# A change to a kernel

A Trainium2 kernel in raw Bass. Each change is traced through the code before it is run; then its result is given, and at the end why.

## The inputs

From the reference program:

~~~python
kernel_name = 'mk_perceiver_d1_seqx_r4_77a807'
~~~

The reference program's inputs, by name, type and shape:

~~~text
x: float32 [64, 32, 256]
ctx_768: float32 [64, 257, 192]
mask_1x1xSxS2_bk0: bool [1, 1, 32, 257]
L0_xattn_ln_gamma: float32 [256]
L0_xattn_ln_beta: float32 [256]
L0_xattn_Wq: float32 [256, 1024]
L0_xattn_Wkv: float32 [192, 2048]
L0_xattn_Wo: float32 [1024, 256]
L0_xattn_bo: float32 [256]
L0_attn_ln_gamma: float32 [256]
L0_attn_ln_beta: float32 [256]
L0_attn_W_qkv: float32 [256, 768]
L0_attn_b_qkv: float32 [768]
L0_attn_W_proj: float32 [256, 256]
L0_attn_b_proj: float32 [256]
L0_ffn_W_r: float32 [256, 256]
L0_ffn_W_k: float32 [256, 256]
L0_ffn_W_v: float32 [256, 256]
L0_ffn_mu_r: float32 [256]
L0_ffn_mu_k: float32 [256]
~~~

## The kernel

This version passes the check below. Parts that the changes do not touch are left out, as marked.

~~~python
from contextlib import ExitStack
import concourse.bass as bass
from concourse import mybir
ALU = mybir.AluOpType
ACT = mybir.ActivationFunctionType
AX = mybir.AxisListType
F32 = mybir.dt.float32
F32R = mybir.dt.float32r
I32 = mybir.dt.int32
U8 = mybir.dt.uint8
P = 128
NB, NQ, DM = 64, 32, 256
NK, DC = 257, 192
NKF = 256
NH, DH = 16, 64
SH, SD = 16, 16
GB = 8
NG = NB // GB
TOK = GB * NQ
XT_TILES = TOK // P
HT = 4
NT = NH // HT
NPAIR = NH // 2
NCTX = 4
EPS = 1e-5
BIG = 3.0e38
MASKED = 1.0e30
EXP_MAX = -87.0
RSQRT_SEED = float(0x5F3759DF)
NEWTON = 3
QK = [("main", 0), ("tail", 0), ("main", 1), ("main", 2), ("tail", 1), ("main", 3)]
N_QK = 2 * len(QK)
FIRST_USE = {0: 10, 3: 12}
PE_ORDER = (
    "S0:0 S1:0 CT:1 OT0 S2:0 S3:0 OT1 LV0 S0:1 P0:0 CT:2 LV1 WO0 XT S1:1 WO1 S2:1 S3:1 P1:0 CT:3 Q0 S0:2 AC:0 T2 S1:2 "
    "P0:1 QT S2:2 S3:2 KT P1:1 S0:3 VR S1:3 AC:1 SC0 P0:2 S2:3 S3:3 P1:2 CT:4 Q1 SC1 AC:2 S0:4 S1:4 P0:3 S2:4 PT0 Q2 CT:5 "
    "PT1 P1:3 S3:4 PV AC:3 T4 CT:6 S0:5 P0:4 PJ S1:5 S2:5 Q3 P1:4 S3:5 CT:7 S0:6 AC:4 T3 S1:6 S2:6 P0:5 S3:6 S0:7 FR P1:5 "
    "S1:7 S2:7 FK AC:5 S3:7 P0:6 FV P1:6 K0 K2 AC:6 P0:7 K4 P1:7 K6 LT K8 AC:7 CT:0 K10").split()
ACT_ORDER = (
    "CU:0 S0:0 OT0 S1:0 CT:1 S2:0 OT1 LV0 CU:1 P0:0 S3:0 CT:2 LV1 XT S0:1 U0:0 S1:1 S2:1 P1:0 U1:0 CT:3 Q0 T2 S3:1 S0:2 "
    "P0:1 QT S1:2 CU:2 U0:1 KT S2:2 P1:1 AC:0 U1:1 S3:2 P0:2 S0:3 S1:3 U0:2 CU:3 CT:4 P1:2 E0 AC:1 U1:2 Q1 S2:3 S3:3 E1 "
    "S0:4 CU:4 P0:3 AC:2 PT0 S1:4 U0:3 PT1 P1:3 U1:3 S2:4 Q2 CT:5 PV T4 CT:6 S3:4 P0:4 AC:3 S0:5 U0:4 S1:5 S2:5 P1:4 CU:5 "
    "U1:4 CT:7 S3:5 Q3 S0:6 T3 M0 CU:6 S1:6 S2:6 P0:5 AC:4 S3:6 U0:5 P1:5 U1:5 EZ S0:7 FK S1:7 S2:7 AC:5 P0:6 U0:6 S3:7 "
    "CU:7 P1:6 K0 U1:6 K1 K2 K3 P0:7 AC:6 K4 K5 U0:7 P1:7 K6 K7 U1:7 K8 K9 CT:0 K10 K11 AC:7").split()
DVE_ORDER = (
    "S0:0 A0 S1:0 A1 R0:0 CL:0 CT:1 S2:0 S3:0 A2 S0:1 CL:1 A3 A4 R1:0 WO0 S1:1 CT:2 R0:1 WO1 B0 S2:1 B1 B2 B3 B4 S3:1 "
    "CT:3 R1:1 S0:2 S1:2 AC:0 S2:2 S3:2 R0:2 KM0 KM1 VR S0:3 S1:3 R1:2 CL:2 AC:1 SC0 KM2 KM3 R0:3 S2:3 CT:4 S3:3 SM0 SC1 "
    "S0:4 R1:3 SM1 S1:4 AC:2 R0:4 CL:3 CL:4 S2:4 CT:5 S3:4 S0:5 AC:3 CT:6 R1:4 PJ S1:5 C0 S2:5 C1 R0:5 C2 C3 S3:5 C4 S0:6 "
    "CT:7 AC:4 S1:6 S2:6 R1:5 M1 S3:6 CL:5 S0:7 R0:6 FR CL:6 S1:7 R1:6 S2:7 SG AC:5 R0:7 S3:7 FV K0 CL:7 K1 R1:7 K2 K3 "
    "AC:6 K4 K5 LT K6 K7 K8 K9 CT:0 AC:7 K10 K11").split()
POOL_ORDER = (
    "CT:1 N0:0 CT:2 XB N1:0 L0:0 L1:0 N0:1 N1:1 CT:3 L0:1 N0:2 L1:1 N1:2 L0:2 X1 L1:2 CT:4 N0:3 W0 N1:3 W1 N0:4 L0:3 CT:5 "
    "L1:3 N1:4 CT:6 L0:4 L1:4 N0:5 CT:7 N1:5 N0:6 L0:5 L1:5 KA LX N1:6 L0:6 N0:7 L1:6 YO N1:7 CT:0 L0:7 L1:7").split()
PE_CLOSING = (
    "OT0 OT1 WO0 WO1 T2 KT QT SC0 VR SC1 PT0 PT1 PV T4 PJ T3 FR FK FV").split()
ACT_CLOSING = (
    "OT0 OT1 T2 KT QT E0 E1 PT0 PT1 PV T4 T3 M0 EZ FK").split()
DVE_CLOSING = (
    "WO0 WO1 B0 B1 B2 B3 B4 KM0 KM1 SC0 KM2 KM3 VR SC1 SM0 SM1 PJ C0 C1 C2 C3 C4 M1 FR SG FV").split()
POOL_CLOSING = (
    "XB X1 W0 W1 KA YO").split()
SETUP = "WK0 Q0 WK1 F0 Q1 WK2 F1 Q2 WK3 F2 Q3".split()
SETUP_TRANSPOSES = [name for name in SETUP if name[0] != "Q"]
POST_NAMES = ("OT0", "OT1", "WO0", "WO1", "T2", "QT", "KT", "VR", "SC0", "SC1", "PT0", "PT1", "PV", "T4",
              "PJ", "T3", "FR", "FK", "FV")
PRE = ("XT", "Q0", "Q1", "Q2", "Q3")
FOR_PRE = PRE + ("A0", "A1", "A2", "A3", "A4") + tuple(f"K{n}" for n in range(N_QK))
OF_BATCH = ("CU", "CL", "U0", "U1", "L0", "L1", "CT", "S0", "S1", "S2", "S3", "R0", "R1", "N0", "N1", "P0", "P1", "AC")
ONCE = ("LV0", "LV1")
OF_GROUP = ("LX", "LT")
AUX = [f"CT{name[3:]}" if name[:2] == "CT" else "LT" for name in PE_ORDER if name[:2] in ("CT", "LT")]
AUX = ["CT0"] + [name for name in AUX if name != "CT0"]
CLOSING_NEEDS = {"WO0": ("OT0", "OT1"), "QT": ("T2",), "KT": ("T2",), "VR": ("T2",), "SC0": ("QT",), "PV": ("PT0", "PT1", "VR"), "T4": ("PV",),
                 "PJ": ("T4",)}
DVE_POST = ("WO0", "WO1", "VR", "SC0", "SC1", "PJ", "FR", "FV")
LOWER_ON_DVE = ("CL",)
LN_LINKS = 5 + 3 * NEWTON
def perceiver_layer(nc, x, ctx_in, mask, g1, be1, Wq, Wkv, Wo, bo, g2, be2, Wqkv, bqkv, Wproj, bproj,
                    Wr, Wk, Wv, mur, muk, out):
    with ExitStack() as es:
        def sb(name, shape, dt=F32):
            return es.enter_context(nc.sbuf_tensor(name, shape, dt))
        def sem(name):
            return es.enter_context(nc.semaphore(name))
        def psum(name):
            return es.enter_context(nc.psum_tensor(name, [P, 512], F32))
        wq = sb("wq", [P, 2, NH * DH])
        nwk = sb("nwk", [P, NPAIR, P])
# ... lines 89 to 98 left out
        G1, B1, G2, B2, MUR, MUK, MUR1, MUK1 = range(8)
# ... lines 100 to 111 left out
        cx_in = [sb(f"cx_in{r}", [P, 2, 256]) for r in range(NCTX)]
# ... lines 113 to 116 left out
        qk_t = sb("qk_t", [P, GB, NH * NQ], F32R)
        sm = sb("sm", [P, 2, NK])
        nmx = sb("nmx", [P, 2, NT])
        ssum = sb("ssum", [P, 2, NT])
        rsum = sb("rsum", [P, 2, NT])
        pr = [sb(f"pr{r}", [P, NT, NK]) for r in range(2)]
        prT = sb("prT", [P, 2, NH * NQ])
        prT_h = sb("prT_h", [P, 2, NH * NQ], F32R)
        prT_l = sb("prT_l", [P, 2, NH * NQ], F32R)
        c_h = [sb(f"c_h{r}", [P, 2, P], F32R) for r in range(2)]
        c_l = [sb(f"c_l{r}", [P, 2, P], F32R) for r in range(2)]
        lastp = sb("lastp", [P, NT, GB])
        spread = sb("spread", [P, GB, NQ])
        lvc = sb("lvc", [P, NG, DH])
        lv = sb("lv", [P, 4, 2, DH])
        acm = sb("acm", [P, NH, TOK])
        act_ = sb("act_", [P, NPAIR, TOK])
        xn = sb("xn", [P, 2, DM])
        xnT = sb("xnT", [P, 2, TOK])
        qT = sb("qT", [P, NPAIR, TOK])
# ... lines 137 to 171 left out
        probT, ac_main, ac_tail, aux, pre, post = (psum(n) for n in ("probT", "ac_main", "ac_tail", "aux", "pre", "post"))
        qk_banks = [(score[0], score[1]), (pre, post)]
        OT_BANKS = {"OT0": (post, pre), "OT1": (aux, ac_main)}
        CLOSING_BANKS = [ac_tail, probT, score[0], score[1], post, pre, aux, ac_main]
# ... lines 176 to 179 left out
        setup_full, setup_copied, left_upper = sem("setup_full"), sem("setup_copied"), sem("left_upper")
        waits_passed = sem("waits_passed")
        x_in, xres_in, stored = sem("x_in"), sem("xres_in"), sem("stored")
        ctx_loaded = [sem(f"ctx_loaded{r}") for r in range(NCTX)]
        lv_ready, col_ready = sem("lv_ready"), sem("col_ready")
        values_full, values_copied, lvc_in = sem("values_full"), sem("values_copied"), sem("lvc_in")
        aux_full, aux_free = sem("aux_full"), sem("aux_free")
        pre_full, pre_free = sem("pre_full"), sem("pre_free")
        post_full = sem("post_full")
        post_copied = {"ScalarE": sem("post_copied_act"), "VectorE": sem("post_copied_dve")}
        qk_full, qk_upper, qk_split, ctx_upper, kM_ready = (sem(n) for n in ("qk_full", "qk_upper", "qk_split", "ctx_upper", "kM_ready"))
        scores_done, scores_masked, exp_done = sem("scores_done"), sem("scores_masked"), sem("exp_done")
        recip_done, probs_ready, lastp_ready = sem("recip_done"), sem("probs_ready"), sem("lastp_ready")
        probT_full, probT_copied = sem("probT_full"), sem("probT_copied")
        prob_upper, prob_lower = sem("prob_upper"), sem("prob_lower")
        c_upper, c_lower = sem("c_upper"), sem("c_lower")
        ac_done, acm_copied, act_copied = sem("ac_done"), sem("acm_copied"), sem("act_copied")
        ln_link = [sem(f"ln_link{n}") for n in range(3)]
        ln_ready = [sem(f"ln_ready{n}") for n in range(3)]
        xb_ready, x1b_ready, smx_ready = sem("xb_ready"), sem("x1b_ready"), sem("smx_ready")
        sexp_done, ssum_done, srecip_done, p2_ready = sem("sexp_done"), sem("ssum_done"), sem("srecip_done"), sem("p2_ready")
        half_mixed, mixed = sem("half_mixed"), sem("mixed")
        ka_ready, er_exp, er_one, r_ready = sem("ka_ready"), sem("er_exp"), sem("er_one"), sem("r_ready")
        y_ready = sem("y_ready")
        x_rows = x.rearrange("b n c -> (b n) c")
        out_rows = out.rearrange("b n c -> (b n) c")
        def token_rows(t, g):
            return t[bass.ds(g * TOK, TOK), :].rearrange("(a p) c -> p a c", p=P)
        def after(eng, s, value):
            if isinstance(value, int) and value <= 0:
                return
            eng.wait_ge(s, value)
        def alone(eng):
            eng.sem_inc(waits_passed)
        def nth(jobs, name, g):
            return g * len(jobs) + list(jobs).index(name) + 1
        def in_order(mine, g):
            order, closing = mine
            return [name for name in (closing if g == NG - 1 else order) if name in POST_NAMES]
        def post_count(mine, name, g):
            jobs = in_order(mine, g)
            return g * len(jobs) + jobs.index(name) + 1
        PE_POST = (PE_ORDER, PE_CLOSING)
        ACT_POST = tuple([name for name in order if name not in DVE_POST] for order in (ACT_ORDER, ACT_CLOSING))
        DVE_POST_JOBS = tuple([name for name in order if name in DVE_POST] for order in (DVE_ORDER, DVE_CLOSING))
        def issued(name, g):
            return post_count(PE_POST, name, g)
        def copied(name, g):
            if g < 0:
                return post_copied["ScalarE"], 0
            if name in DVE_POST:
                return post_copied["VectorE"], post_count(DVE_POST_JOBS, name, g)
            return post_copied["ScalarE"], post_count(ACT_POST, name, g)
        def post_bank(name, g):
            if g == NG - 1:
                return CLOSING_BANKS[closing_place(name) % len(CLOSING_BANKS)]
            return post
        def ot_banks(name, g):
            if g == NG - 1:
                return OT_BANKS[name]
            return post, pre
        def closing_place(name):
            return [n for n in in_order(PE_POST, NG - 1) if n not in OT_BANKS].index(name)
        def closing_before(name):
            n = closing_place(name) - len(CLOSING_BANKS)
            if n >= 0:
                return [x for x in in_order(PE_POST, NG - 1) if x not in OT_BANKS][n]
            return {-4: "OT0", -3: "OT0", -2: "OT1", -1: "OT1"}.get(n)
# ... lines 248 to 256 left out
                        own = g
                    else:
                        own = g + 1 if name in FOR_PRE else g - 1
                    if 0 <= own < NG:
                        yield name, own, int(j) if j else None
            for name in closing:
                yield name, NG - 1, None
        def context_lower(eng, g, j):
            eng.wait_ge(c_upper, g * GB + j + 1)
            eng.tensor_tensor(c_l[j % 2][:], cx_in[j % NCTX][:, :, 0:P], c_h[j % 2][:], ALU.subtract).then_inc(c_lower, 1)
        def prob_lower_part(eng, g, j, half):
            n = 2 * (g * GB + j) + half + 1
            eng.wait_ge(prob_upper, n)
            cut = slice(half * 256, (half + 1) * 256)
            eng.tensor_tensor(prT_l[:, :, cut], prT[:, :, cut], prT_h[:, :, cut], ALU.subtract).then_inc(prob_lower, 1)
        def lower_parts(eng, name, g, j, mine):
            if not mine:
                return
            if name == "CL":
                context_lower(eng, g, j)
            else:
                prob_lower_part(eng, g, j, int(name[1]))
        es.enter_context(nc.allow_non_contiguous_dma(reason="per-channel vectors, one element to a partition"))
        block = es.enter_context(nc.Block())
        N_WEIGHTS, N_STAGED_FFN, N_SMALL, N_SETUP, N_ZEROED = 8, 3, 7, 8, 4
        @block.sync
        def _(sp):
            def load_ctx(b, slot):
                rows = ctx_in[bass.ds(b, 1), 0:NKF, :].rearrange("o (k p) c -> p (o k) c", p=P)
                sp.dma_start(cx_in[slot][:, :, 0:DC], rows).then_inc(ctx_loaded[slot], 16)
                sp.dma_start(cx_in[slot][:, :, DC:256], rows[:, :, P:DC]).then_inc(ctx_loaded[slot], 16)
            def column(v):
                return v.rearrange("(k p) -> p k", p=P)
            sp.dma_start(xn[:], token_rows(x_rows, 0)).then_inc(x_in, 16)
            sp.dma_start(wq[:], Wq.rearrange("(k p) n -> p k n", p=P)).then_inc(wq_in, 16)
            sp.dma_start(wk_main, Wkv[0:P, 0:NH * DH]).then_inc(wk_staged, 16)
            sp.dma_start(wk_tail, Wkv[P:DC, 0:NH * DH]).then_inc(wk_staged, 16)
            sp.dma_start(left_in[:, 0:DC], ctx_in[:, NKF, :]).then_inc(wk_staged, 16)
            sp.dma_start(left_in[:, DC:256], ctx_in[:, NKF, P:DC]).then_inc(wk_staged, 16)
            for n, v in ((G1, g1), (B1, be1), (G2, g2), (B2, be2), (MUR, mur), (MUK, muk)):
                sp.dma_start(cols[:, n, :], column(v)).then_inc(small_in, 16)
# ... lines 298 to 314 left out
            def store(g):
                sp.wait_ge(y_ready, g + 1)
                sp.dma_start(token_rows(out_rows, g), yo[:]).then_inc(stored, 16)
            def load_residual(g):
                after(sp, y_ready, g)
                sp.dma_start(xb[:], token_rows(x_rows, g)).then_inc(xres_in, 16)
            def spread_last_values():
                sp.wait_ge(values_copied, 2)
                for h in range(NH):
                    row = ((h % 4) * 4 + h // 4) * GB
                    sp.dma_start(lvc[row:row + GB], last_values[:, h * DH:(h + 1) * DH]).then_inc(lvc_in, 16)
            def group(g, has_pre, has_post):
                if has_pre:
                    sp.wait_ge(pre_full, nth(PRE, "XT", g))
                    sp.dma_start(xn[:], token_rows(x_rows, g + 1)).then_inc(x_in, 16)
                if has_post:
# ... lines 331 to 344 left out
        def _(pool):
# ... lines 346 to 356 left out
            def columns(b, name):
                after(pool, scores_done, (b - 1) * NT)
                alone(pool)
                r = int(name[2]) % 2
                pool.tensor_copy(cT_h[r][:, :, NKF], left_h[:, :, bass.ds(b, 1)].rearrange("p k o -> p (k o)"))
                pool.tensor_copy(cT_l[r][:, :, NKF], left_l[:, :, bass.ds(b, 1)].rearrange("p k o -> p (k o)")).then_inc(col_ready, 1)
            def spread_values(g):
                if g == 0:
                    pool.wait_ge(lvc_in, 16 * NH)
                after(pool, post_full, issued("OT1", g - 1))
                alone(pool)
                own = keep[:].rearrange("p t e -> p (t e)").unsqueeze(2).broadcast_to([P, 8, DH])
                mine = lvc[:, bass.ds(g, 1), :].broadcast_to([P, 8, DH])
                pool.tensor_tensor(lv[:].rearrange("p t e d -> p (t e) d"), mine, own, ALU.mult).then_inc(lv_ready, 1)
# ... lines 371 to 383 left out
            def job(name, g):
# ... lines 385 to 402 left out
                elif name == "YO":
                    pool.wait_ge(*copied("FV", g))
                    after(pool, stored, 16 * g)
                    pool.tensor_tensor(yo[:], er, x2[:], ALU.add).then_inc(y_ready, 1)
            def run():
                for name, g, j in stream(POOL_ORDER, POOL_CLOSING):
                    if name == "CT":
                        columns(g * GB + j, f"CT{j}")
                    elif name in ("N0", "N1"):
                        normalise(g, j, int(name[1]))
                    elif name == "LX":
                        spread_values(g)
                    elif name in ("CL", "L0", "L1"):
                        lower_parts(pool, name, g, j, name not in LOWER_ON_DVE)
                    else:
                        job(name, g)
# ... lines 419 to 424 left out
        def _(pe):
            def transposes(bank, src):
                for a in range(2):
                    for k in range(2):
                        last = pe.transpose(bank[:, k * TOK + a * P:k * TOK + (a + 1) * P], src[:, a, k * P:(k + 1) * P], ident[:])
                return last
# ... lines 431 to 444 left out
            def qk_job(n, g):
# ... lines 446 to 449 left out
                if d == 0:
                    after(pe, scores_masked, g * GB * NT)
                    pe.wait_ge(pre_free, nth(PRE, "Q3", g))
                if d == 1:
                    after(pe, *copied("FV", g - 2))
                    if g == 1:
                        pe.wait_ge(values_copied, 2)
                if d >= 2:
                    pe.wait_ge(qk_split, g * N_QK + n - 2)
                kind, at = QK[d]
                if kind == "main":
                    for i in range(2):
                        for e in range(2):
                            rows, pair = slice(e * 64, e * 64 + 64), 2 * at + i
                            last = pe.matmul(banks[e][:, i * TOK:(i + 1) * TOK], nwk[rows, pair, :], qT[rows, pair, :], start=True, stop=True)
                            if i == 1:
                                last.then_inc(qk_full, 1)
                else:
                    for u in range(2):
                        for e in range(2):
                            for c in range(2):
                                rows, pair = slice(e * 64, e * 64 + 64), 4 * at + 2 * u + c
                                last = pe.matmul(banks[e][c * 64:c * 64 + 64, u * TOK:(u + 1) * TOK], nwkt[rows, pair, :], qT[rows, pair, :],
                                                 start=True, stop=True)
                            if u == 1:
                                last.then_inc(qk_full, 1)
            def aux_job(name, g):
                after(pe, aux_free, nth(AUX, name, g) - 1)
                if name[:2] == "CT":
                    j = int(name[2])
                    pe.wait_ge(ctx_loaded[j % NCTX], g * 32 * (GB // NCTX) + 32 * (j // NCTX + 1))
                    for m in range(2):
                        for k in range(2):
                            last = pe.transpose(aux[:, k * NKF + m * P:k * NKF + (m + 1) * P],
                                                cx_in[j % NCTX][:, m, k * P:(k + 1) * P], ident[:])
                else:
                    pe.wait_ge(lastp_ready, (g + 1) * GB)
                    last = pe.transpose(aux[0:NT * GB, 0:P], lastp[:].rearrange("p t b -> p (t b)"), ident[:])
                last.then_inc(aux_full, 1)
            def last_row_values(n):
                if n == 1:
                    pe.wait_ge(values_copied, 1)
                for r in range(2):
                    own = post[0:NB, :].rearrange("b (t r x) -> b t r x", r=2, x=P)[:, :, r, :]
                    main = wvn[:, n * 512:(n + 1) * 512].rearrange("p (t r x) -> p t r x", r=2, x=P)[:, :, r, :]
                    pe.matmul(own, left[:, 0, :], main, start=(r == 0), stop=False, skip_group_check=True)
                    last = pe.matmul(own, left[:, 1 + r, :], wvt[:, 2 * n:2 * n + 2, :], start=False, stop=True, skip_group_check=True)
                last.then_inc(values_full, 1)
            def scores(g, j, t):
                n = j * NT + t
                if j == 0 and t in FIRST_USE:
                    pe.wait_ge(qk_split, g * N_QK + FIRST_USE[t])
                if n >= 2:
                    pe.wait_ge(scores_masked, g * GB * NT + n - 1)
                if t == 0:
                    pe.wait_ge(aux_free, nth(AUX, f"CT{j}", g))
                    pe.wait_ge(col_ready, g * GB + j + 1)
                tile = slice(t * P, (t + 1) * P)
# ... lines 508 to 511 left out
                last.then_inc(scores_done, 1)
            def prob_transposes(g, j, half):
                n = 2 * (g * GB + j) + half
                pe.wait_ge(probs_ready, n + 1)
                after(pe, probT_copied, n)
                for m in range(2):
                    for i in range(2):
                        last = pe.transpose(probT[:, m * 256 + i * P:m * 256 + (i + 1) * P],
                                            pr[j % 2][:, 2 * half + i, m * P:(m + 1) * P], ident[:])
                last.then_inc(probT_full, 1)
            def weigh(g, j):
                n = 2 * (g * GB + j) + 2
                after(pe, acm_copied, g * GB + j)
                after(pe, act_copied, g * GB + j)
                pe.wait_ge(probT_copied, n)
                for m in range(2):
                    by_pair = prT[:, m, :].rearrange("p (n r x) -> p n r x", r=2, x=2 * NQ)
                    for r in range(2):
                        pe.matmul(ac_tail[r * 64:r * 64 + 64, 0:TOK], cx_in[j % NCTX][:, m, P:DC], by_pair[:, :, r, :],
                                  start=(m == 0), stop=(m == 1))
                pe.wait_ge(c_lower, g * GB + j + 1)
                pe.wait_ge(prob_upper, n)
                for m in range(2):
                    pe.matmul(ac_main[:], c_h[j % 2][:, m, :], prT_h[:, m, :], start=(m == 0), stop=False)
                    pe.matmul(ac_main[:], c_l[j % 2][:, m, :], prT_h[:, m, :], start=False, stop=False)
                pe.wait_ge(prob_lower, n)
                for m in range(2):
                    last = pe.matmul(ac_main[:], c_h[j % 2][:, m, :], prT_l[:, m, :], start=False, stop=(m == 1))
                last.then_inc(ac_done, 1)
            def post_job(name, g):
                if name not in POST_NAMES:
                    return
                bank = None if name in OT_BANKS else post_bank(name, g)
                order = in_order(PE_POST, g)
                n = order.index(name)
                if g == NG - 1:
                    for need in CLOSING_NEEDS.get(name, ()):
# ... lines 549 to 559 left out
                if name[:2] == "OT":
                    m = int(name[2])
                    banks = ot_banks(name, g)
                    if m == 0:
                        pe.wait_ge(acm_copied, (g + 1) * GB)
                        pe.wait_ge(act_copied, (g + 1) * GB)
                        pe.wait_ge(aux_free, (g + 1) * len(AUX))
                        pe.wait_ge(lv_ready, g + 1)
                        pe.wait_ge(values_copied, 2)
                        pe.wait_ge(qk_split, N_QK * (NG if g >= NG - 2 else g + 2))
                    quads = [(2 * m + i, slice(i * TOK, (i + 1) * TOK)) for i in range(2)]
                    for n, half in quads:
# ... lines 572 to 576 left out
                    for n, half in quads:
                        for r in range(2):
                            rows = slice(r * 64, r * 64 + 64)
                            for e in range(2):
                                pe.matmul(banks[r][e * 64:e * 64 + 64, half], wvt[rows, n, e * DH:(e + 1) * DH], act_[rows, 2 * n + e, :],
                                          start=False, stop=False, skip_group_check=True)
                    for n, half in quads:
                        for r in range(2):
                            rows = slice(r * 64, r * 64 + 64)
                            last = pe.matmul(banks[r][:, half], lv[rows, n].rearrange("p e d -> p (e d)"),
                                             spread[rows].rearrange("p b q -> p (b q)"), start=False, stop=True, skip_group_check=True)
                elif name[:2] == "WO":
                    a = int(name[2])
                    for k in range(NPAIR):
                        last = pe.matmul(bank[:, 0:DM], qT[:, k, a * P:(a + 1) * P], wo[:, k, :],
                                         start=(k == 0), stop=(k == NPAIR - 1))
                elif name == "T2":
                    pe.wait_ge(ln_ready[1], g + 1)
                    last = transposes(bank, hn)
                elif name in ("QT", "KT"):
# ... lines 597 to 713 left out
        def _(act):
            def pre_job(name, g):
                act.wait_ge(pre_full, nth(PRE, name, g))
                if name == "XT":
                    for k in range(2):
                        last = act.activation(xnT[:, k, :], pre[:, k * TOK:(k + 1) * TOK], ACT.Identity,
                                              bias=cols[:, B1, k:k + 1], scale=cols[:, G1, k:k + 1])
                else:
                    n = int(name[1])
                    last = act.activation(qT[:, 2 * n:2 * n + 2, :].rearrange("p n t -> p (n t)"), pre[:], ACT.Copy)
                last.then_inc(pre_free, 1)
            def qk_copy(n, g):
                act.wait_ge(qk_full, g * N_QK + n + 1)
                d, e = divmod(n, 2)
                kind, at = QK[d]
                bank = qk_banks[d % 2][e]
                if kind == "main":
                    dst = qk_h[:, :, 4 * at * NQ:(4 * at + 4) * NQ].rearrange("p b (i e q) -> p b i e q", e=2, q=NQ)[:, :, :, e]
                    act.activation(dst, bank[:].rearrange("p (i b q) -> p b i q", i=2, q=NQ), ACT.Copy).then_inc(qk_upper, 1)
                else:
                    for c in range(2):
# ... lines 735 to 738 left out
            def context(b, name, g):
                act.wait_ge(aux_full, nth(AUX, name, g))
                after(act, scores_done, (b - 1) * NT)
                r = int(name[2]) % 2
                act.activation(cT_h[r][:, :, 0:NKF], aux[:].rearrange("p (k m) -> p k m", k=2), ACT.Copy).then_inc(ctx_upper, 1)
            def exponent(g, j, t):
                act.wait_ge(scores_masked, g * GB * NT + j * NT + t + 1)
                if t == 0:
                    after(act, probT_full, 2 * (g * GB + j - 1))
                    after(act, lastp_ready, g * GB + j - 1)
                act.activation(pr[j % 2][:, t, :], sm[:, t % 2, :], ACT.Exp, bias=nmx[:, j % 2, t:t + 1], scale=-1.0,
                               accum_out=ssum[:, j % 2, t:t + 1]).then_inc(exp_done, 1)
            def prob_copy(g, j, half):
                act.wait_ge(probT_full, 2 * (g * GB + j) + half + 1)
                if half == 0:
                    after(act, ac_done, g * GB + j)
                act.activation(prT[:, :, half * 256:(half + 1) * 256], probT[:].rearrange("p (m c) -> p m c", m=2),
                               ACT.Copy).then_inc(probT_copied, 1)
            def prob_upper_part(g, j, half):
                act.wait_ge(probT_copied, 2 * (g * GB + j) + half + 1)
                cut = slice(half * 256, (half + 1) * 256)
                act.activation(prT_h[:, :, cut], prT[:, :, cut], ACT.Copy).then_inc(prob_upper, 1)
            def context_upper(g, j):
                act.wait_ge(aux_full, nth(AUX, f"CT{j}", g))
                after(act, ac_done, g * GB + j - 1)
                act.activation(c_h[j % 2][:], cx_in[j % NCTX][:, :, 0:P], ACT.Copy).then_inc(c_upper, 1)
            def weighed(g, j):
                act.wait_ge(ac_done, g * GB + j + 1)
                act.activation(acm[:, :, j * NQ:(j + 1) * NQ], ac_main[:].rearrange("p (h q) -> p h q", q=NQ),
                               ACT.Copy).then_inc(acm_copied, 1)
            def post_job(name, g):
                if name not in ("OT0", "OT1", "T2", "QT", "KT", "E0", "E1", "PT0", "PT1", "PV", "T4", "T3", "M0", "FK", "EZ"):
                    return
                if name in ("E0", "E1"):
                    a = int(name[1])
                    act.wait_ge(*copied(f"SC{a}", g))
                    act.activation(sc[:, a], sc[:, a], ACT.Exp, scale=float(SD) ** -0.5).then_inc(sexp_done, 1)
                    return
                if name == "M0":
                    act.wait_ge(*copied("T3", g))
                    for n, mu1 in enumerate((MUR1, MUK1)):
                        for k in range(2):
                            last = act.activation(mixt[:, 2 * n + k, :].rearrange("p (b q) -> p b q", q=NQ), x3T[:, k, :, 0:NQ],
                                                  ACT.Copy, scale=cols[:, mu1, k:k + 1])
                        last.then_inc(half_mixed, 1)
                    return
                if name == "EZ":
                    act.wait_ge(*copied("FR", g))
                    act.activation(er, er, ACT.Exp, scale=-1.0).then_inc(er_exp, 1)
                    return
                bank = None if name in OT_BANKS else post_bank(name, g)
                act.wait_ge(post_full, issued(name, g))
                if name[:2] == "OT":
                    m = int(name[2])
                    for r in range(2):
                        dst = qT[:, 4 * m:4 * m + 4, :].rearrange("p (n r) t -> p n r t", r=2)[:, :, r, :]
                        last = act.activation(dst, ot_banks(name, g)[r][:].rearrange("p (n t) -> p n t", n=2), ACT.Copy)
                elif name == "T2":
                    for k in range(2):
                        last = act.activation(hT[:, k, :], bank[:, k * TOK:(k + 1) * TOK], ACT.Identity,
                                              bias=cols[:, B2, k:k + 1], scale=cols[:, G2, k:k + 1])
                elif name == "QT":
                    for k in range(2):
                        last = act.activation(q2T[:, k, :], bank[:, k * TOK:(k + 1) * TOK], ACT.Identity, bias=bcol[:, k:k + 1])
                elif name == "KT":
                    for k in range(2):
                        last = act.activation(kT2[:, k, :], bank[:, k * TOK:(k + 1) * TOK], ACT.Identity, bias=bcol[:, 2 + k:3 + k])
                elif name[:2] == "PT":
                    last = act.activation(p2T[:, int(name[2])].rearrange("p c q -> p (c q)"), bank[:], ACT.Copy)
                elif name == "PV":
                    last = act.activation(cv[:].rearrange("p a c -> p (a c)"), bank[:], ACT.Copy)
                elif name == "T4":
                    for k in range(2):
                        last = act.activation(cvT[:, k, :], bank[:, k * TOK:(k + 1) * TOK], ACT.Identity, bias=bcol[:, 4 + k:5 + k])
                elif name == "T3":
                    last = act.activation(x3T[:, :, :, 1:NQ + 1], bank[:].rearrange("p (k b q) -> p k b q", k=2, q=NQ), ACT.Copy)
                elif name == "FK":
                    after(act, ka_ready, g)
                    last = act.activation(kr.rearrange("p k t -> p (k t)"), bank[:], ACT.Relu)
                last.then_inc(post_copied["ScalarE"], 1)
# ... lines 819 to 864 left out
        def _(dve):
            def layer_norm(n, stage, g, src, dst, scale, shift):
                def linked(i):
                    dve.wait_ge(ln_link[n], g * LN_LINKS + i)
                w, y, q = lw[:, n, 0, :], lw[:, n, 1, :], lw[:, n, 2, :]
                if stage == 0:
                    dve.bn_stats(st[:, n, 0, :], src[:, 0, :])
                    dve.bn_stats(st[:, n, 1, :], src[:, 1, :]).then_inc(ln_link[n], 1)
                    linked(1)
                    alone(dve)
                    dve.bn_aggr(mv[:, n, 0, :], st[:, n, 0, :])
                    dve.bn_aggr(mv[:, n, 1, :], st[:, n, 1, :]).then_inc(ln_link[n], 1)
                elif stage < 4:
                    if stage == 1:
                        linked(2)
                        dve.tensor_scalar(w, mv[:, n, :, 1], scale, shift, ALU.mult, ALU.add).then_inc(ln_link[n], 1)
                        linked(3)
                        dve.tensor_scalar(li[:, n, :], w.bitcast(I32), 1, None, ALU.logical_shift_right).then_inc(ln_link[n], 1)
                        linked(4)
                        dve.tensor_scalar(y.bitcast(I32), li[:, n, :], -1.0, RSQRT_SEED, ALU.mult, ALU.add).then_inc(ln_link[n], 1)
                    i = 5 + 3 * (stage - 1)
                    linked(i)
# ... lines 887 to 889 left out
                    linked(i + 2)
                    dve.scalar_tensor_tensor(out=y, in0=q, scalar=1.5, in1=y, op0=ALU.add, op1=ALU.mult).then_inc(ln_link[n], 1)
                else:
                    linked(LN_LINKS)
# ... lines 894 to 897 left out
            def norm_input(stage, g):
                if stage == 0:
                    dve.wait_ge(x_in, 16 * (g + 1))
                layer_norm(0, stage, g, xn, xn, 1.0 + EPS, EPS * EPS)
            def qk_lower(n, g):
                dve.wait_ge(qk_upper, g * N_QK + n + 1)
                d, e = divmod(n, 2)
                kind, at = QK[d]
                bank = qk_banks[d % 2][e]
                if kind == "main":
                    upper, dst = (t[:, :, 4 * at * NQ:(4 * at + 4) * NQ].rearrange("p b (i e q) -> p b i e q", e=2, q=NQ)[:, :, :, e] for t in (qk_h, qk_l))
                    dve.tensor_tensor(dst, bank[:].rearrange("p (i b q) -> p b i q", i=2, q=NQ), upper, ALU.subtract).then_inc(qk_split, 1)
                else:
                    heads = qk_t[:, :, 8 * at * NQ:(8 * at + 8) * NQ].rearrange("p b (u x q) -> p b u x q", u=2, q=NQ)
                    for c in range(2):
                        own, other = slice(c * 64, c * 64 + 64), slice(64 - c * 64, 128 - c * 64)
                        last = dve.tensor_tensor(heads[other, :, :, 2 * c + e], bank[own].rearrange("p (u b q) -> p b u q", u=2, q=NQ),
                                                 heads[own, :, :, 2 * c + e], ALU.subtract)
                    last.then_inc(qk_split, 1)
            def ctx_lower(b, name, g):
                dve.wait_ge(ctx_upper, b + 1)
                r = int(name[2]) % 2
                dve.tensor_tensor(cT_l[r][:, :, 0:NKF], aux[:].rearrange("p (k m) -> p k m", k=2),
                                  cT_h[r][:, :, 0:NKF], ALU.subtract).then_inc(aux_free, 1)
            def mask_scores(g, j, t):
                n = g * GB * NT + j * NT + t
                dve.wait_ge(scores_done, n + 1)
                after(dve, exp_done, n - 1)
                alone(dve)
                dve.tensor_tensor_reduce(sm[:, t % 2, :], score[t % 2][:, 0:NK], mbias[:], DH ** -0.5, BIG,
                                         ALU.add, ALU.min, nmx[:, j % 2, t:t + 1]).then_inc(scores_masked, 1)
            def reciprocals(g, j, half):
                dve.wait_ge(exp_done, g * GB * NT + j * NT + 2 * half + 2)
                s = slice(2 * half, 2 * half + 2)
                dve.reciprocal(rsum[:, j % 2, s], ssum[:, j % 2, s]).then_inc(recip_done, 1)
            def prob_copy(g, j, half):
                dve.wait_ge(probT_full, 2 * (g * GB + j) + half + 1)
                if half == 0:
                    after(dve, ac_done, g * GB + j)
                dve.tensor_copy(prT[:, :, half * 256:(half + 1) * 256], probT[:].rearrange("p (m c) -> p m c", m=2)).then_inc(probT_copied, 1)
            def weighed(g, j):
                dve.wait_ge(ac_done, g * GB + j + 1)
                dve.tensor_copy(act_[:, :, j * NQ:(j + 1) * NQ],
                                ac_tail[:, 0:TOK].rearrange("p (n q) -> p n q", q=NQ)).then_inc(act_copied, 1)
            def aux_job(name, g):
                if name == "LT":
                    dve.wait_ge(aux_full, nth(AUX, name, g))
                    for r in range(4):
                        own = aux[0:NQ, r * NQ:(r + 1) * NQ].unsqueeze(1).broadcast_to([NQ, GB, NQ])
                        last = dve.tensor_tensor(spread[r * NQ:(r + 1) * NQ], own,
                                                 seqm[:].unsqueeze(2).broadcast_to([NQ, GB, NQ]), ALU.mult)
                    last.then_inc(aux_free, 1)
            def post_job(name, g):
                bank = post_bank(name, g) if name in POST_NAMES and name not in OT_BANKS else None
                if name in ("WO0", "WO1"):
# ... lines 953 to 955 left out
                    after(dve, y_ready, g)
                    dve.tensor_tensor(x1[:, a, :], bank[:, 0:DM], xb[:, a, :], ALU.add).then_inc(post_copied["VectorE"], 1)
                elif name[0] == "B":
                    if name == "B0":
                        dve.wait_ge(*copied("WO1", g))
                    layer_norm(1, int(name[1]), g, x1, hn, 1.0 + EPS, EPS * EPS)
                elif name[:2] == "KM":
                    a, c = divmod(int(name[2]), 2)
                    if name == "KM0":
                        dve.wait_ge(*copied("KT", g))
                    if name == "KM2":
                        dve.wait_ge(post_full, issued("SC0", g))
                    dve.tensor_tensor(kM[:, c], kT2[:, c, a * P:(a + 1) * P].unsqueeze(1).broadcast_to([P, 8, P]),
                                      headm[:].unsqueeze(2).broadcast_to([P, 8, P]), ALU.mult).then_inc(kM_ready, 1)
                elif name[:2] == "SC":
                    a = int(name[2])
                    dve.wait_ge(post_full, issued(name, g))
                    rows = bank[:].rearrange("p (h k) -> p h k", k=NQ)
                    dve.tensor_reduce(smx[:, a, :], rows, AX.X, ALU.max).then_inc(smx_ready, 1)
                    dve.wait_ge(smx_ready, 2 * g + a + 1)
                    dve.tensor_tensor(sc[:, a], rows, smx[:, a, :].unsqueeze(2).broadcast_to([P, SH, NQ]),
                                      ALU.subtract).then_inc(post_copied["VectorE"], 1)
                elif name[:2] == "SM":
                    a = int(name[2])
                    dve.wait_ge(sexp_done, 2 * g + a + 1)
                    dve.tensor_reduce(ssm[:, a, :], sc[:, a], AX.X, ALU.add).then_inc(ssum_done, 1)
                    dve.wait_ge(ssum_done, 4 * g + 2 * a + 1)
                    dve.tensor_scalar(ssm[:, a, :], ssm[:, a, :], 1e-12, None, ALU.max).then_inc(ssum_done, 1)
# ... lines 984 to 992 left out
                elif name == "PJ":
                    dve.wait_ge(post_full, issued(name, g))
                    dve.wait_ge(x1b_ready, g + 1)
                    dve.tensor_tensor(x2[:].rearrange("p a c -> p (a c)"), bank[:], xb[:].rearrange("p a c -> p (a c)"),
                                      ALU.add).then_inc(post_copied["VectorE"], 1)
                elif name[0] == "C":
                    if name == "C0":
                        dve.wait_ge(*copied("PJ", g))
                    layer_norm(2, int(name[1]), g, x2, hn, 1.0, EPS)
                elif name == "M1":
# ... lines 1003 to 1076 left out
_INS = ["x", "ctx_768", "mask_1x1xSxS2_bk0", "L0_xattn_ln_gamma", "L0_xattn_ln_beta", "L0_xattn_Wq", "L0_xattn_Wkv",
        "L0_xattn_Wo", "L0_xattn_bo", "L0_attn_ln_gamma", "L0_attn_ln_beta", "L0_attn_W_qkv", "L0_attn_b_qkv",
        "L0_attn_W_proj", "L0_attn_b_proj", "L0_ffn_W_r", "L0_ffn_W_k", "L0_ffn_W_v", "L0_ffn_mu_r", "L0_ffn_mu_k"]
_OUTS = [((NB, NQ, DM), "float32")]
def kernel(**inputs):
# ... lines 1082 to 1087 left out
    for name in _INS:
        a = _np.ascontiguousarray(inputs[name])
        arrays[f"in_{name}_dram"] = a
        args.append(nc.dram_tensor(f"in_{name}_dram", a.shape, _mybir.dt.from_np(a.dtype), kind="ExternalInput").ap())
    for i, (shape, dtype) in enumerate(_OUTS):
        dt = _mybir.dt.from_np(_np.dtype(dtype))
        args.append(nc.dram_tensor(f"out_{i}_dram", shape, dt, kind="ExternalOutput").ap())
# ... lines 1095 to 1098 left out
~~~

## The check

Each version is built for the chip and then run in the instruction-level simulator with its race detector on. The run must end, and the outputs must be finite and agree with the reference within bounds. A version can fail by a data race, a semaphore race, a deadlock, NaN or inf, wrong values, a read of memory that it has not written, or a refusal by the build. The simulator fills memory that was never written with NaN and refuses most reads of bytes that still belong to an earlier tile.

## Change 1, to the kernel above

~~~diff
--- before.py
+++ after.py
@@ -32,25 +32,25 @@
 N_QK = 2 * len(QK)
 FIRST_USE = {0: 10, 3: 12}
 PE_ORDER = (
-    "S0:0 S1:0 CT:1 OT0 S2:0 S3:0 OT1 LV0 S0:1 P0:0 CT:2 LV1 WO0 XT S1:1 WO1 S2:1 S3:1 P1:0 CT:3 Q0 S0:2 AC:0 T2 S1:2 "
-    "P0:1 QT S2:2 S3:2 KT P1:1 S0:3 VR S1:3 AC:1 SC0 P0:2 S2:3 S3:3 P1:2 CT:4 Q1 SC1 AC:2 S0:4 S1:4 P0:3 S2:4 PT0 Q2 CT:5 "
-    "PT1 P1:3 S3:4 PV AC:3 T4 CT:6 S0:5 P0:4 PJ S1:5 S2:5 Q3 P1:4 S3:5 CT:7 S0:6 AC:4 T3 S1:6 S2:6 P0:5 S3:6 S0:7 FR P1:5 "
-    "S1:7 S2:7 FK AC:5 S3:7 P0:6 FV P1:6 K0 K2 AC:6 P0:7 K4 P1:7 K6 LT K8 AC:7 CT:0 K10").split()
+    "OT0 CT:1 S0:0 S1:0 OT1 LV0 S2:0 S3:0 LV1 CT:2 S0:1 WO0 P0:0 S1:1 WO1 P1:0 S2:1 S3:1 AC:0 S0:2 P0:1 T2 S1:2 XT "
+    "S2:2 P1:1 QT S3:2 CT:3 Q0 KT AC:1 S0:3 VR CT:4 P0:2 S1:3 SC0 P1:2 S2:3 S3:3 Q1 AC:2 SC1 P0:3 S0:4 Q2 PT0 S1:4 "
+    "P1:3 S2:4 PT1 Q3 S3:4 CT:5 PV AC:3 P0:4 T4 S0:5 S1:5 CT:6 PJ P1:4 S2:5 S3:5 AC:4 CT:7 T3 S0:6 S1:6 P0:5 S2:6 FR "
+    "S3:6 P1:5 FK AC:5 P0:6 S0:7 S1:7 P1:6 S2:7 S3:7 FV AC:6 K0 K2 P0:7 K4 P1:7 LT K6 AC:7 K8 CT:0 K10").split()
 ACT_ORDER = (
-    "CU:0 S0:0 OT0 S1:0 CT:1 S2:0 OT1 LV0 CU:1 P0:0 S3:0 CT:2 LV1 XT S0:1 U0:0 S1:1 S2:1 P1:0 U1:0 CT:3 Q0 T2 S3:1 S0:2 "
-    "P0:1 QT S1:2 CU:2 U0:1 KT S2:2 P1:1 AC:0 U1:1 S3:2 P0:2 S0:3 S1:3 U0:2 CU:3 CT:4 P1:2 E0 AC:1 U1:2 Q1 S2:3 S3:3 E1 "
-    "S0:4 CU:4 P0:3 AC:2 PT0 S1:4 U0:3 PT1 P1:3 U1:3 S2:4 Q2 CT:5 PV T4 CT:6 S3:4 P0:4 AC:3 S0:5 U0:4 S1:5 S2:5 P1:4 CU:5 "
-    "U1:4 CT:7 S3:5 Q3 S0:6 T3 M0 CU:6 S1:6 S2:6 P0:5 AC:4 S3:6 U0:5 P1:5 U1:5 EZ S0:7 FK S1:7 S2:7 AC:5 P0:6 U0:6 S3:7 "
-    "CU:7 P1:6 K0 U1:6 K1 K2 K3 P0:7 AC:6 K4 K5 U0:7 P1:7 K6 K7 U1:7 K8 K9 CT:0 K10 K11 AC:7").split()
+    "CU:0 OT0 CT:1 S0:0 S1:0 OT1 LV0 S2:0 S3:0 LV1 CT:2 S0:1 P0:0 CU:1 U0:0 S1:1 P1:0 U1:0 S2:1 S3:1 AC:0 CU:2 S0:2 "
+    "P0:1 T2 S1:2 XT U0:1 S2:2 P1:1 QT U1:1 S3:2 CT:3 Q0 KT AC:1 S0:3 CT:4 P0:2 U0:2 S1:3 P1:2 S2:3 U1:2 E0 S3:3 Q1 "
+    "CU:3 AC:2 CU:4 E1 P0:3 S0:4 Q2 PT0 S1:4 U0:3 P1:3 S2:4 PT1 U1:3 Q3 S3:4 CT:5 PV AC:3 P0:4 CU:5 U0:4 T4 S0:5 S1:5 "
+    "CT:6 P1:4 U1:4 S2:5 S3:5 AC:4 CT:7 T3 M0 S0:6 S1:6 P0:5 U0:5 CU:6 S2:6 EZ S3:6 P1:5 U1:5 FK AC:5 CU:7 P0:6 S0:7 "
+    "U0:6 S1:7 P1:6 U1:6 S2:7 S3:7 AC:6 K0 K1 K2 P0:7 K3 U0:7 K4 P1:7 U1:7 K5 K6 AC:7 K7 K8 K9 CT:0 K10 K11").split()
 DVE_ORDER = (
-    "S0:0 A0 S1:0 A1 R0:0 CL:0 CT:1 S2:0 S3:0 A2 S0:1 CL:1 A3 A4 R1:0 WO0 S1:1 CT:2 R0:1 WO1 B0 S2:1 B1 B2 B3 B4 S3:1 "
-    "CT:3 R1:1 S0:2 S1:2 AC:0 S2:2 S3:2 R0:2 KM0 KM1 VR S0:3 S1:3 R1:2 CL:2 AC:1 SC0 KM2 KM3 R0:3 S2:3 CT:4 S3:3 SM0 SC1 "
-    "S0:4 R1:3 SM1 S1:4 AC:2 R0:4 CL:3 CL:4 S2:4 CT:5 S3:4 S0:5 AC:3 CT:6 R1:4 PJ S1:5 C0 S2:5 C1 R0:5 C2 C3 S3:5 C4 S0:6 "
-    "CT:7 AC:4 S1:6 S2:6 R1:5 M1 S3:6 CL:5 S0:7 R0:6 FR CL:6 S1:7 R1:6 S2:7 SG AC:5 R0:7 S3:7 FV K0 CL:7 K1 R1:7 K2 K3 "
-    "AC:6 K4 K5 LT K6 K7 K8 K9 CT:0 AC:7 K10 K11").split()
+    "CT:1 S0:0 CL:0 A0 S1:0 A1 S2:0 S3:0 A2 R0:0 A3 R1:0 CT:2 S0:1 WO0 A4 S1:1 WO1 CL:1 R0:1 B0 S2:1 S3:1 B1 B2 B3 "
+    "AC:0 B4 R1:1 S0:2 S1:2 S2:2 S3:2 CT:3 R0:2 AC:1 CL:2 KM0 S0:3 R1:2 KM1 VR CT:4 S1:3 SC0 S2:3 KM2 R0:3 KM3 S3:3 "
+    "SM0 CL:3 AC:2 SC1 R1:3 S0:4 SM1 S1:4 CL:4 S2:4 R0:4 S3:4 CT:5 AC:3 R1:4 S0:5 S1:5 CT:6 R0:5 PJ C0 S2:5 C1 CL:5 C2 "
+    "S3:5 C3 AC:4 C4 CT:7 R1:5 S0:6 M1 S1:6 R0:6 S2:6 FR S3:6 SG CL:6 AC:5 R1:6 S0:7 S1:7 R0:7 CL:7 S2:7 S3:7 FV AC:6 "
+    "K0 K1 R1:7 K2 K3 K4 LT K5 K6 AC:7 K7 K8 K9 CT:0 K10 K11").split()
 POOL_ORDER = (
-    "CT:1 N0:0 CT:2 XB N1:0 L0:0 L1:0 N0:1 N1:1 CT:3 L0:1 N0:2 L1:1 N1:2 L0:2 X1 L1:2 CT:4 N0:3 W0 N1:3 W1 N0:4 L0:3 CT:5 "
-    "L1:3 N1:4 CT:6 L0:4 L1:4 N0:5 CT:7 N1:5 N0:6 L0:5 L1:5 KA LX N1:6 L0:6 N0:7 L1:6 YO N1:7 CT:0 L0:7 L1:7").split()
+    "XB CT:1 N0:0 CT:2 N1:0 L0:0 L1:0 N0:1 N1:1 X1 L0:1 CT:3 L1:1 N0:2 N1:2 CT:4 L0:2 L1:2 N0:3 W0 N1:3 W1 L0:3 N0:4 "
+    "CT:5 L1:3 N1:4 L0:4 CT:6 L1:4 N0:5 CT:7 N1:5 N0:6 LX L0:5 L1:5 KA N1:6 L0:6 N0:7 L1:6 YO N1:7 L0:7 L1:7 CT:0").split()
 PE_CLOSING = (
     "OT0 OT1 WO0 WO1 T2 KT QT SC0 VR SC1 PT0 PT1 PV T4 PJ T3 FR FK FV").split()
 ACT_CLOSING = (
@@ -123,8 +123,9 @@
         prT = sb("prT", [P, 2, NH * NQ])
         prT_h = sb("prT_h", [P, 2, NH * NQ], F32R)
         prT_l = sb("prT_l", [P, 2, NH * NQ], F32R)
-        c_h = [sb(f"c_h{r}", [P, 2, P], F32R) for r in range(2)]
-        c_l = [sb(f"c_l{r}", [P, 2, P], F32R) for r in range(2)]
+        c_hl = [sb(f"c_hl{r}", [P, 2, 2 * DC], F32R) for r in range(2)]
+        UPPER, TAILS, LOWER = slice(0, P), slice(P, 2 * DC - P), slice(2 * DC - P, 2 * DC)
+        act_low = sb("act_low", [64, NH * NQ])
         lastp = sb("lastp", [P, NT, GB])
         spread = sb("spread", [P, GB, NQ])
         lvc = sb("lvc", [P, NG, DH])
@@ -192,7 +193,7 @@
         recip_done, probs_ready, lastp_ready = sem("recip_done"), sem("probs_ready"), sem("lastp_ready")
         probT_full, probT_copied = sem("probT_full"), sem("probT_copied")
         prob_upper, prob_lower = sem("prob_upper"), sem("prob_lower")
-        c_upper, c_lower = sem("c_upper"), sem("c_lower")
+        c_upper, c_lower, tail_lower = sem("c_upper"), sem("c_lower"), sem("tail_lower")
         ac_done, acm_copied, act_copied = sem("ac_done"), sem("acm_copied"), sem("act_copied")
         ln_link = [sem(f"ln_link{n}") for n in range(3)]
         ln_ready = [sem(f"ln_ready{n}") for n in range(3)]
@@ -263,7 +264,9 @@
                 yield name, NG - 1, None
         def context_lower(eng, g, j):
             eng.wait_ge(c_upper, g * GB + j + 1)
-            eng.tensor_tensor(c_l[j % 2][:], cx_in[j % NCTX][:, :, 0:P], c_h[j % 2][:], ALU.subtract).then_inc(c_lower, 1)
+            c, src = c_hl[j % 2], cx_in[j % NCTX]
+            eng.tensor_tensor(c[:, :, DC:2 * P], src[:, :, P:DC], c[:, :, P:DC], ALU.subtract)
+            eng.tensor_tensor(c[:, :, LOWER], src[:, :, 0:P], c[:, :, UPPER], ALU.subtract).then_inc(c_lower, 1)
         def prob_lower_part(eng, g, j, half):
             n = 2 * (g * GB + j) + half + 1
             eng.wait_ge(prob_upper, n)
@@ -460,8 +463,10 @@
                 if kind == "main":
                     for i in range(2):
                         for e in range(2):
-                            rows, pair = slice(e * 64, e * 64 + 64), 2 * at + i
-                            last = pe.matmul(banks[e][:, i * TOK:(i + 1) * TOK], nwk[rows, pair, :], qT[rows, pair, :], start=True, stop=True)
+                            for c in range(2):
+                                rows, cut, pair = slice(e * 64, e * 64 + 64), slice(c * 64, c * 64 + 64), 2 * at + i
+                                last = pe.matmul(banks[e][cut, i * TOK:(i + 1) * TOK], nwk[rows, pair, cut], qT[rows, pair, :],
+                                                 start=True, stop=True)
                             if i == 1:
                                 last.then_inc(qk_full, 1)
                 else:
@@ -487,7 +492,9 @@
                     last = pe.transpose(aux[0:NT * GB, 0:P], lastp[:].rearrange("p t b -> p (t b)"), ident[:])
                 last.then_inc(aux_full, 1)
             def last_row_values(n):
-                if n == 1:
+                if n == 0:
+                    pe.wait_ge(qk_split, N_QK)
+                else:
                     pe.wait_ge(values_copied, 1)
                 for r in range(2):
                     own = post[0:NB, :].rearrange("b (t r x) -> b t r x", r=2, x=P)[:, :, r, :]
@@ -523,20 +530,17 @@
                 n = 2 * (g * GB + j) + 2
                 after(pe, acm_copied, g * GB + j)
                 after(pe, act_copied, g * GB + j)
-                pe.wait_ge(probT_copied, n)
-                for m in range(2):
-                    by_pair = prT[:, m, :].rearrange("p (n r x) -> p n r x", r=2, x=2 * NQ)
-                    for r in range(2):
-                        pe.matmul(ac_tail[r * 64:r * 64 + 64, 0:TOK], cx_in[j % NCTX][:, m, P:DC], by_pair[:, :, r, :],
-                                  start=(m == 0), stop=(m == 1))
                 pe.wait_ge(c_lower, g * GB + j + 1)
                 pe.wait_ge(prob_upper, n)
+                c = c_hl[j % 2]
                 for m in range(2):
-                    pe.matmul(ac_main[:], c_h[j % 2][:, m, :], prT_h[:, m, :], start=(m == 0), stop=False)
-                    pe.matmul(ac_main[:], c_l[j % 2][:, m, :], prT_h[:, m, :], start=False, stop=False)
+                    pe.matmul(ac_main[:], c[:, m, UPPER], prT_h[:, m, :], start=(m == 0), stop=False)
+                    pe.matmul(ac_main[:], c[:, m, LOWER], prT_h[:, m, :], start=False, stop=False)
+                    pe.matmul(ac_tail[:], c[:, m, TAILS], prT_h[:, m, :], start=(m == 0), stop=False)
                 pe.wait_ge(prob_lower, n)
                 for m in range(2):
-                    last = pe.matmul(ac_main[:], c_h[j % 2][:, m, :], prT_l[:, m, :], start=False, stop=(m == 1))
+                    pe.matmul(ac_main[:], c[:, m, UPPER], prT_l[:, m, :], start=False, stop=(m == 1))
+                    last = pe.matmul(ac_tail[:], c[:, m, TAILS], prT_l[:, m, :], start=False, stop=(m == 1))
                 last.then_inc(ac_done, 1)
             def post_job(name, g):
                 if name not in POST_NAMES:
@@ -583,8 +587,9 @@
                     for n, half in quads:
                         for r in range(2):
                             rows = slice(r * 64, r * 64 + 64)
-                            last = pe.matmul(banks[r][:, half], lv[rows, n].rearrange("p e d -> p (e d)"),
-                                             spread[rows].rearrange("p b q -> p (b q)"), start=False, stop=True, skip_group_check=True)
+                            for e in range(2):
+                                last = pe.matmul(banks[r][e * 64:e * 64 + 64, half], lv[rows, n, e, :],
+                                                 spread[rows].rearrange("p b q -> p (b q)"), start=False, stop=True, skip_group_check=True)
                 elif name[:2] == "WO":
                     a = int(name[2])
                     for k in range(NPAIR):
@@ -750,20 +755,23 @@
                                accum_out=ssum[:, j % 2, t:t + 1]).then_inc(exp_done, 1)
             def prob_copy(g, j, half):
                 act.wait_ge(probT_full, 2 * (g * GB + j) + half + 1)
-                if half == 0:
-                    after(act, ac_done, g * GB + j)
+                after(act, prob_lower, 2 * (g * GB + j - 1) + half + 1)
                 act.activation(prT[:, :, half * 256:(half + 1) * 256], probT[:].rearrange("p (m c) -> p m c", m=2),
                                ACT.Copy).then_inc(probT_copied, 1)
             def prob_upper_part(g, j, half):
                 act.wait_ge(probT_copied, 2 * (g * GB + j) + half + 1)
+                if half == 0:
+                    after(act, ac_done, g * GB + j)
                 cut = slice(half * 256, (half + 1) * 256)
                 act.activation(prT_h[:, :, cut], prT[:, :, cut], ACT.Copy).then_inc(prob_upper, 1)
             def context_upper(g, j):
                 act.wait_ge(aux_full, nth(AUX, f"CT{j}", g))
                 after(act, ac_done, g * GB + j - 1)
-                act.activation(c_h[j % 2][:], cx_in[j % NCTX][:, :, 0:P], ACT.Copy).then_inc(c_upper, 1)
+                act.activation(c_hl[j % 2][:, :, 0:DC], cx_in[j % NCTX][:, :, 0:DC], ACT.Copy).then_inc(c_upper, 1)
             def weighed(g, j):
                 act.wait_ge(ac_done, g * GB + j + 1)
+                after(act, act_copied, g * GB + j)
+                act.activation(act_low[:], ac_tail[64:128], ACT.Copy).then_inc(tail_lower, 1)
                 act.activation(acm[:, :, j * NQ:(j + 1) * NQ], ac_main[:].rearrange("p (h q) -> p h q", q=NQ),
                                ACT.Copy).then_inc(acm_copied, 1)
             def post_job(name, g):
@@ -930,15 +938,13 @@
                 dve.wait_ge(exp_done, g * GB * NT + j * NT + 2 * half + 2)
                 s = slice(2 * half, 2 * half + 2)
                 dve.reciprocal(rsum[:, j % 2, s], ssum[:, j % 2, s]).then_inc(recip_done, 1)
-            def prob_copy(g, j, half):
-                dve.wait_ge(probT_full, 2 * (g * GB + j) + half + 1)
-                if half == 0:
-                    after(dve, ac_done, g * GB + j)
-                dve.tensor_copy(prT[:, :, half * 256:(half + 1) * 256], probT[:].rearrange("p (m c) -> p m c", m=2)).then_inc(probT_copied, 1)
             def weighed(g, j):
-                dve.wait_ge(ac_done, g * GB + j + 1)
-                dve.tensor_copy(act_[:, :, j * NQ:(j + 1) * NQ],
-                                ac_tail[:, 0:TOK].rearrange("p (n q) -> p n q", q=NQ)).then_inc(act_copied, 1)
+                dve.wait_ge(tail_lower, g * GB + j + 1)
+                upper, lower = (t.rearrange("p (n r e q) -> p n r e q", r=2, e=2, q=NQ) for t in (ac_tail[0:64], act_low[:]))
+                for r in range(2):
+                    own = act_[r * 64:r * 64 + 64, :, j * NQ:(j + 1) * NQ].rearrange("p (n e) q -> p n e q", e=2)
+                    last = dve.tensor_tensor(own, upper[:, :, r], lower[:, :, r], ALU.add)
+                last.then_inc(act_copied, 1)
             def aux_job(name, g):
                 if name == "LT":
                     dve.wait_ge(aux_full, nth(AUX, name, g))
~~~

### Trace

1. Hunks in the diff's order.
- Orders: all four per-engine job strings are permuted. `OT0` opens PE, and `XB` opens Pool.
- Buffers: `c_h`/`c_l` (four of [P,2,128]) become `c_hl` (two of [P,2,384]). `act_low` [64,512] is new. `UPPER`=0:128, `TAILS`=128:256, `LOWER`=256:384.
- Semaphore `tail_lower` is new.
- `context_lower` makes two subtractions with one `c_lower` increment.
- `qk_job` main: each matmul is split into two 64-column tiles.
- `last_row_values(0)` waits `qk_split` 12.
- `weigh`: the fp32 tail from `cx_in`/`prT` is replaced by F32R `TAILS` into all of `ac_tail`, and the `probT_copied` wait goes.
- OT: the `lv` matmul is split by `e`.
- ACT: `prob_copy` waits `prob_lower`; `prob_upper_part` takes the `ac_done` wait; `context_upper` copies 192 columns; `weighed` also copies `ac_tail[64:128]`.
- DVE: `prob_copy` is removed, and `weighed` adds the two halves.

2. Who fills `c_hl`? ACT writes 0:192 from `cx_in[..., 0:DC]`. DVE writes 192:256 as `src[P:DC] - c[P:DC]`, and 256:384 as `src[0:P] - c[UPPER]`. All 384 columns are written. The increment is on the second subtraction, and the Trainium skill's PSUM page describes the VectorE queue as strict FIFO, so the first is earlier work on that queue. Neither reads what the other writes. PE waits `c_lower` b+1 before any read.

3. Can `CU:j` overwrite a slot still in use? It waits `ac_done` ≥ b-1, so batches 0..b-2 are finished, and the slot's last user is b-2. For j=2, b=2 the value is 1, which is batch 0. In the ACT string `AC:0 CU:2`, `CU:3 AC:2 CU:4`, `AC:5 CU:7` all satisfy it from PE jobs issued earlier.

4. Tail arithmetic. The `TAILS` stationary operand is [128,128]: outputs 0:64 are upper tail, 64:128 lower tail. Against `prT_h` and then `prT_l`, the halves sum to (hi+lo)(ph+pl). The bank is 512 fp32 = 2 KiB. `start` comes on m=0 with `prT_h`, `stop` on m=1 with `prT_l`. The `ac_main` group is open alongside, but in another bank, so clearing written bits in one does not touch the other.

5. Does the layout survive? Formerly `ac_tail[r*64]` held columns (n, x) with x=(e,q), read as pair 2n+e. Now `"p (n r e q)"` gives n=4, and `upper[:, :, r]` is [64,4,2,32]. `own` is `act_[r*64.., (n e), q]`, also [64,4,2,32]. Pair 2n+e receives head (n,r,e), as before. Inputs start at partition 0, one in PSUM and one in SBUF, so the two-PSUM-input hazard does not arise. Output at partition 64 differs from its inputs, as tail `qk_lower` also has it.

6. `act_low` and `ac_tail` ordering. ACT waits `ac_done` b+1 and `act_copied` b, copies, and increments `tail_lower`. DVE waits `tail_lower` b+1, so its bank read follows ACT's. PE's next `weigh` waits `act_copied` b, which covers both readers. First trip: `act_copied` 0 is skipped and nothing has read `act_low`. ACT's following copy reads `ac_main`, another bank, so no collision.

7. `prT` was guarded by `ac_done` when PE read it. Its readers are now U (ACT) and L (Pool). `prob_copy` for b waits `prob_lower` 2(b-1)+half+1. For b=1, half 0 the value is 1, that is `L0:0`, which itself waited `prob_upper` 1. For b=7, half 1 it is 14, `L1:6`. Pool runs L0,L1 in batch order, so counts identify halves.

8. `prT_h`/`prT_l` against PE's previous reads: `U0:j` waits `ac_done` b; `U1:j` is later on ACT. Pool's L waits that `prob_upper`. On PE the removed `probT_copied` wait is implied, since `prob_upper` n follows `probT_copied` n.

9. Do the new waits form a cycle? ACT `P0:2` needs `L0:1`; Pool has `N1:1 X1 L0:1`; `U0:1` precedes `P0:2` on ACT, and `X1` depends on an early WO1. `P0:4` needs 7, `L0:3`, behind `W0 N1:3 W1`; W0/W1 need SM0/SM1, which need `E0`/`E1`, both ahead of `P0:4`. `P1:7` needs 14, `L1:6`, ahead of `YO`. `U0:7` needs `ac_done` 7, and ACT `AC:6` is earlier. `AC:j` on ACT waits DVE's `AC:j-1`; for j=2 DVE's `AC:1` follows `CT:3 R0:2`, fed by ACT jobs already passed.

10. c_lower on PE: `AC:3` needs `CL:3`, which DVE runs after SM0 and before `AC:2`. It needs ACT `CU:3`, placed before `AC:2`. PE `AC:2` needs only `CL:2`. `CL:5` sits after C1, before PE `AC:5` needs it. No loop.

11. End of group. PE: `FV AC:6 K0 K2 P0:7 K4 P1:7 LT K6 AC:7 K8 CT:0 K10`. K4 needs `qk_split` +2, and DVE has K0 K1 before `R1:7`. `P1:7` needs N1:7, which needs R1:7 (after K1) and YO (after FV). LT needs lastp, from N1:7 presumably. K6 needs +4 (K2 K3). K8 needs +6 (K4 K5). K10 needs +8 (K7, after DVE's `AC:7`). ACT `AC:7` precedes K7. It drains.

12. Start of group. PE `OT0` waits `acm_copied`, `act_copied`, `aux_free`, `lv_ready`, `qk_split`, all produced by the previous iteration. DVE's first job `CT:1` waits ACT CT:1, after OT0 on both PE and ACT. Pool `XB` formerly preceded N1:0, hence AC:0, so a residual load tied to AC:0 would already have hung. The waits in `XB` are left out.

13. LV0 moved ahead of `S3:0`, whose `FIRST_USE` 12 used to protect `post` from the last qk reads. Does anything replace it? `if n == 0: pe.wait_ge(qk_split, N_QK)` does, with the same 12. `left` readiness: `S0:0` with `col_ready` still precedes.

14. AUX stays CT0..CT7, LT, so `nth` values are unchanged. The post order in ACT (`OT0 OT1 T2 QT KT PT0 PT1 PV T4 T3 FK`) and DVE (`WO0 WO1 VR SC0 SC1 PJ FR FV`) matches PE's relative order.

15. Column-split matmuls: `nwk[rows, pair, cut]` is K=64, M=64, with output partitions `cut`. Row tiles e=0 and e=1 go to different banks, as the skill's tensor page on tiling and its PSUM page on row tiles require. The `lv` split keeps r per bank likewise. The `qk_full` increment sits on the last of each bank, and matmuls complete in order.

16. Removed DVE `prob_copy`: `DVE_ORDER` has no P job, so it is never called. `cx_in` loses its PE weigh reader; the others finish before `c_lower`, which `ac_done` implies. The reload lines in `group` are left out.

17. Space: `c_hl` adds 2048 bytes and `act_low` 2048, a growth of 4096 bytes per partition. The total cannot be formed, because many allocations are left out.

18. Weighing: no printed line yields a race, a cycle, or an unwritten read. The riskiest new access is DVE's read of `ac_tail[0:64]` with `act_low`; `dve.wait_ge(tail_lower, g * GB + j + 1)` closes it, and `after(act, act_copied, g * GB + j)` closes its reuse. The residual risks are the 4 KiB growth and the hidden waits. The forecast is a pass.

Verdict before the run: it passes the check (chance of passing: 82 in 100).

### Result

The version passed the check.

## Why change 1 passed

A near version failed with a data race:

~~~text
PsumBankConflict: PSUM bank conflict (core 0): PE WRITE(post) and the earlier DVE READ(post) both use PSUM bank 7, partitions 0-31, and nothing orders them: the earlier instruction is DVE instruction #53 and engine PE is only synchronized with DVE instructions through #51.
Prior Instruction I-10777 : DVE TensorTensor wait:S[qk_upper]>=12 out=[dt.float32r@qk_l_set+416:[[4096, 128], [512, 8], [64, 2], [1, 32]]] in=[dt.float32@post_set:[[512, 128], [32, 8], [256, 2], [1, 32]], dt.float32r@qk_h_set+416:[[4096, 128], [512, 8], [64, 2], [1, 32]]] op=AluOpType.subtract  update:S[qk_split]++1
[cut]
~~~

From that version to this one:

~~~diff
--- before.py
+++ after.py
@@ -464,6 +464,8 @@
                     for i in range(2):
                         for e in range(2):
-                            rows, pair = slice(e * 64, e * 64 + 64), 2 * at + i
-                            last = pe.matmul(banks[e][:, i * TOK:(i + 1) * TOK], nwk[rows, pair, :], qT[rows, pair, :], start=True, stop=True)
+                            for c in range(2):
+                                rows, cut, pair = slice(e * 64, e * 64 + 64), slice(c * 64, c * 64 + 64), 2 * at + i
+                                last = pe.matmul(banks[e][cut, i * TOK:(i + 1) * TOK], nwk[rows, pair, cut], qT[rows, pair, :],
+                                                 start=True, stop=True)
                             if i == 1:
                                 last.then_inc(qk_full, 1)
@@ -491,5 +493,7 @@
                 last.then_inc(aux_full, 1)
             def last_row_values(n):
-                if n == 1:
+                if n == 0:
+                    pe.wait_ge(qk_split, N_QK)
+                else:
                     pe.wait_ge(values_copied, 1)
                 for r in range(2):
@@ -584,6 +588,7 @@
                         for r in range(2):
                             rows = slice(r * 64, r * 64 + 64)
-                            last = pe.matmul(banks[r][:, half], lv[rows, n].rearrange("p e d -> p (e d)"),
-                                             spread[rows].rearrange("p b q -> p (b q)"), start=False, stop=True, skip_group_check=True)
+                            for e in range(2):
+                                last = pe.matmul(banks[r][e * 64:e * 64 + 64, half], lv[rows, n, e, :],
+                                                 spread[rows].rearrange("p b q -> p (b q)"), start=False, stop=True, skip_group_check=True)
                 elif name[:2] == "WO":
                     a = int(name[2])
~~~

The easiest place to break is the `post` bank at start-up. QK entry 5 uses `qk_banks[1]`, so its e=1 half is in `post`, and DVE's read of it gives the twelfth `qk_split`. On PE, `S0:0` waits for only 10 (`FIRST_USE = {0: 10, 3: 12}`). The old order had `S3:0`, with its wait for 12, ahead of `LV0`. The new order is `S0:0 S1:0 OT1 LV0 S2:0 S3:0`, so `LV0` loses that cover. This version restores it with `if n == 0: pe.wait_ge(qk_split, N_QK)`, where `N_QK` is 12.

The near version has no such wait. Its message names DVE #53, which waits `qk_upper>=12`, reads `post_set` and increments `qk_split`. PE is synchronized only through #51, which fits a wait for 10: the tenth and twelfth increments are two instructions apart if `K10` and `K11` directly follow. The PE write is likely `last_row_values(0)`; the message as printed does not name its instruction. The rule comes from the message: a PE write and a DVE read of one bank on the same partitions need an order. The PSUM page agrees (bank × quadrant). The column splits in the other two hunks put no wait before `LV0`.

On a chip. No chip run of this version is shown, and a pass in the simulator leaves that open.

The trace in hindsight. The forecast was right. Step 13 decided it: it saw `LV0` pass `S3:0` and matched the lost 12 with `qk_split, N_QK`. Step 18 ranked the `tail_lower` handoff as riskiest instead; that handoff is sound too, but the near version broke at step 13's place.

No step's conclusion is false here. Step 6 is loose in one count: the `weigh` that follows batch b waits `act_copied` b+1, not b, and that is the value which covers batch b's readers.

Recounted: `L1:6` gives 14, `P0:4` needs 7, `K10` needs +8, and growth is 2048 + 2048 = 4096 bytes. Steps 9 (what `X1`, `W0`, `W1` need), 11 (`lastp` "presumably"), 12 (`XB`), 13 (`left`) and 16 (reload) rested on left-out lines or guesses. The pass settles these for the simulator, along with the space doubt of step 17.

To carry over. When a job that writes a shared PSUM bank is moved earlier in an engine's order, list the waits of every job it overtakes, and check that some wait still ahead of it counts the bank's last reader on the other engine.
